# A change to a kernel

A Trainium2 kernel in raw Bass. Each change is traced through the code before it is run; then its result is given, and at the end why.

## The inputs

From the reference program:

~~~python
kernel_name = 'mk_gnn_preln_d4_gnn_r8_69f7ee'
~~~

The reference program's inputs, by name, type and shape:

~~~text
x: float32 [12500, 64]
src: int32 [200000]
dst: int32 [200000]
edge_attr_16: float32 [200000, 16]
edge_type_8: int32 [200000]
edge_weight: float32 [200000]
edge_weight1: float32 [200000, 1]
node_type_4: int32 [12500]
L0_gnn_Wk: float32 [4, 64, 64]
L0_gnn_Wq: float32 [4, 64, 64]
L0_gnn_Wv: float32 [4, 64, 64]
L0_gnn_Wa: float32 [4, 64, 64]
L0_gnn_rel_att: float32 [4, 8, 16, 16]
L0_gnn_rel_msg: float32 [4, 8, 16, 16]
L0_gnn_rel_pri: float32 [4, 8]
L1_gnn_Wa: float32 [64, 64]
L1_gnn_att_w: float32 [128, 1]
L1_gnn_Wg: float32 [64, 64]
L1_gnn_gate_w: float32 [192, 1]
L2_gnn_coeff: float32 [64, 4]
L3_gnn_W1: float32 [144, 64]
L3_gnn_b1: float32 [64]
L3_gnn_W2: float32 [144, 64]
L3_gnn_b2: float32 [64]
L3_gnn_W3: float32 [144, 64]
L3_gnn_b3: float32 [64]
~~~

## The kernel

This version passes the check below. Parts that the changes do not touch are left out, as marked.

~~~python
from contextlib import ExitStack
import numpy as np
import concourse.bass as bass
from concourse import mybir
ALU = mybir.AluOpType
ACT = mybir.ActivationFunctionType
AX = mybir.AxisListType.X
F32 = mybir.dt.float32
BF16 = mybir.dt.bfloat16
F16 = mybir.dt.float16
I32 = mybir.dt.int32
U32 = mybir.dt.uint32
P = 128
N = 12500
E = 200000
D = 64
# ... lines 17 to 24 left out
assert 0 < REST < T
CN = 46
J = -(-E // (P * CN)) * CN
NCN = J // CN
C = 23
NC = J // C
assert NC * C == J
EP = P * J
LAST = E - (P - 1) * J
assert NC % 2 == 0 and 0 < LAST < J and T % 2 == 0
C1 = C + 1
HF = D // 2
GRP = 14
assert T % GRP == 0
# ... lines 39 to 48 left out
assert STAT <= P and J % STEP == 0 and RING % STEP == 0
# ... lines 50 to 66 left out
assert PART * PARTS > P * T and 2 * (SEGS + 1) <= 512
def wait(eng, sem, value):
    if isinstance(value, int) and value <= 0:
        return
    eng.wait_ge(sem, value)
    if not isinstance(value, int) and eng is CARRIER.get("sync"):
        eng.sem_inc(CARRIER["passed"], 1)
CARRIER = {}
def loop(eng, count, body):
    body(0)
    with eng.Fori(1, count) as i:
        body(i)
def unroll(count, body):
    for i in range(count):
        body(i)
def sl(i, scale, offset, size):
    start = i * scale + offset
    return slice(start, start + size) if isinstance(start, int) else bass.ds(start, size)
class Gnn:
    pass
def bc(ap, shape):
    return ap.to_broadcast(shape)
def alloc(nc, ctx):
# ... lines 90 to 96 left out
    g.keep = sb("keep", [P, J])
    g.pen = sb("pen", [P, J])
    g.pre = sb("pre", [P, J])
    g.src = sb("src", [P, J], I32)
    g.spread = sb("spread", [P, J])
    g.first = sb("first", [P, 1], I32)
    g.fix = sb("fix", [P, 1], I32)
    g.start_i = sb("start_i", [P, T], I32)
    g.end_i = sb("end_i", [P, T], I32)
# ... lines 106 to 130 left out
    g.end_tab = dram("end_tab", [NP, 1], I32)
    g.dst_tab = dram("dst_tab", [P * SEGS, SEG], I32)
    g.q_tab = dram("q_tab", [NP, D])
    g.q_start = dram("q_start", [EP + NP, D])
    g.s_tab = dram("s_tab", [NP, 1])
    g.s_start = dram("s_start", [EP + NP, 1])
# ... lines 137 to 139 left out
    g.rows0 = dram("rows0", [EP + P + 1, R0])
    g.rows1 = dram("rows1", [EP + P + 1, R1])
    g.rows3 = dram("rows3", [EP + P + 1, R3])
    g.rows3b = dram("rows3b", [EP + P + 1, D])
# ... lines 144 to 158 left out
def view(g, at, *shape, dt=F32):
    n = int(np.prod(shape))
    if dt in (BF16, F16):
        ap = g.arena[:, at:at + -(-n // 2)].bitcast(dt)[:, 0:n]
        end = at + -(-n // 2)
    else:
        ap = g.arena[:, at:at + n]
        end = at + n
        if dt != F32:
            ap = ap.bitcast(dt)
    assert end <= ARENA, end
    if len(shape) == 2:
        ap = ap.rearrange("p (a b) -> p a b", b=shape[1])
    if len(shape) == 3:
        ap = ap.rearrange("p (a b c) -> p a b c", b=shape[1], c=shape[2])
    return ap, end
def kept_dst(g):
    return view(g, ARENA - JP, JP, dt=I32)[0]
# ... lines 177 to 180 left out
    xs, at = view(g, at, GRP, D)
    mean, at = view(g, at, GRP)
    var, at = view(g, at, GRP)
    return (xs, mean, var), at
def norm_cols(nc, dve, g, i, bufs, s_n, s_root):
    v = nc.vector
    xs, mean, var = bufs
    cols, full = sl(i, GRP, 0, GRP), [P, GRP, D]
# ... lines 189 to 193 left out
    v.tensor_tensor(g.H[:, cols, :], g.X[:, cols, :], mean.unsqueeze(2).to_broadcast(full), ALU.subtract)\
# ... lines 195 to 204 left out
    v.scalar_tensor_tensor(out=g.H[:, cols, :], in0=g.H[:, cols, :], scalar=0.0,
                           in1=var.unsqueeze(2).to_broadcast(full), op0=ALU.max, op1=ALU.mult).then_inc(s_n, 1)
# ... lines 207 to 209 left out
def first_phase(nc, ctx, g, a):
    sem = lambda n: new_sem(nc, ctx, "fp_" + n)
    s_pad, s_din, s_xin, s_ein, s_w, s_wlate, s_wconv, s_zero = map(sem, (
# ... lines 213 to 219 left out
    s_start, s_look, s_d, s_one = map(sem, ("starts", "ends_stored", "d", "types"))
    s_win = pool_sem(g, "windows")
    s_lkd = pool_sem(g, "looked")
    s_scat = pool_sem(g, "scattered")
    s_st = [sem("stored0"), sem("stored1")]
    GROUP = 8
    TWOS = T // 2
    PER = GROUP // 2
    FULL = T // GROUP
    TAIL = T - FULL * GROUP
    assert T % 2 == 0 and PER % 2 == 0 and TAIL == 2
# ... lines 231 to 242 stand in the diff
    sq = q
    hm, at = view(g, at, GROUP, NT * D)
# ... lines 245 to 249 left out
    zeros, at = view(g, at, J)
    prev, at = view(g, at, 1, dt=I32)
    ty, at = view(g, at, T, dt=I32)
    tyf, at = view(g, at, T)
    ht[1], _ = view(g, at, 4 * P)
    att, at = view(g, at, ET, D)
    pri, at = view(g, at, ET)
    waT, at = view(g, at, 2 * D)
    vecs, at = view(g, at, 8)
    a2cols, at = view(g, at, P)
    steps_at = at
    steps, at = view(g, at, PART * PARTS, dt=BF16)
    attT, _ = view(g, at, ET, D)
    iota_i, at = view(g, at, PART, dt=I32)
    iota_h, at = view(g, at, PART, dt=F16)
# ... lines 265 to 267 left out
    begin_i, at = view(g, at, PARTS, dt=I32)
    begin, at = view(g, at, PARTS)
    heads, at = view(g, at, 1)
    limits, at = view(g, at, PARTS)
    bits, at = view(g, at, SEGS, dt=I32)
    samp, at = view(g, at, 2, S1, dt=BF16)
    delta, at = view(g, at, 2, S1, dt=BF16)
    dm, at = view(g, at, P)
    dm_b, at = view(g, at, P, dt=BF16)
    node_i, at = view(g, at, T1, dt=I32)
    node, at = view(g, at, T1)
    row, at = view(g, at, T1)
    inner_seg, at = view(g, at, T1)
    seg_i, at = view(g, at, T1, dt=I32)
    position, at = view(g, at, T1)
    part_i, at = view(g, at, 1, dt=I32)
    part, at = view(g, at, 1)
    look, at = view(g, at, 1, dt=I32)
    f, at = view(g, at, 8)
    dst_all = kept_dst(g)
    dst = dst_all[:, 0:J]
    assert at <= ARENA - JP, at
    window, over = view(g, steps_at, T1, SEG, dt=I32)
    window_l, over = view(g, over, T1, SEG, dt=BF16)
    tb[1], over = view(g, over, 2, ET, 2 * D)
    assert over <= steps_at + PART * PARTS // 2 + PART + -(-PART // 2)
    src, idx8 = g.src[:, :], g.spread[:, :].bitcast(I32)
# ... lines 295 to 301 stand in the diff
        ps_t = bank("turn")
        ps_k = [bank(f"kv{b}") for b in range(2)]
        ps_b = [[bank(f"tab{b}{k}") for k in range(2)] for b in range(2)]
# ... lines 305 to 310 left out
        def _(sp):
# ... lines 312 to 317 left out
            sp.wait_ge(s_pad, 1)
            edges_in(dst, a["dst"], s_din)
            sp.wait_ge(s_pad, 3)
# ... lines 321 to 326 left out
            sp.dma_start(g.dst_tab.rearrange("(p s) k -> p (s k)", p=P), dst_all).then_inc(s_dst, 16)
            sp.wait_ge(s_pad, 4)
            load(prev[1:P, :], a["dst"][0:(P - 1) * J].rearrange("(p j) -> p j", j=J)[:, J - 1:J], s_ein, slow=True)
            for buf, flat in ((src, a["src"]), (idx8, a["edge_type_8"]),
                              (g.pre[:, :], a["edge_weight1"].rearrange("e one -> (e one)"))):
                edges_in(buf, flat, s_ein)
            sp.wait_ge(s_pad, 5)
            sp.dma_start(g.s_start[0:EP, :].rearrange("(p j) a -> p (j a)", p=P), zeros).then_inc(s_zero, 16)
# ... lines 335 to 357 stand in the diff
                load(g.Wz[0:D, k, :], wk[0:D, :], s_wconv)
                load(g.Wt[0:D, k, :], wk[D:2 * D, :], s_wconv)
                to = g.Wz if k else g.Wt
                load(to[D:D + ED, k, :], wk[2 * D:2 * D + ED, :], s_wconv)
# ... lines 362 to 370 stand in the diff
            for b in range(2):
                wait(sp, s_st[b], 16 * ((TWOS + 1 - b) // 2))
        @block.gpsimd
        def _(pool):
# ... lines 375 to 380 left out
            pool.affine_select(out=g.ident[:, :], in_=g.ident[:, :], compare_op=ALU.not_equal, fill=1.0,
                               base=0, pattern=[[-1, P]], channel_multiplier=1).then_inc(s_const, 1)
            pool.wait_ge(s_const, 6)
            pool.affine_select(out=dm, in_=g.ident[:, :], compare_op=ALU.not_equal, fill=-1.0,
                               base=1, pattern=[[-1, P]], channel_multiplier=1).then_inc(s_const, 1)
            pool.wait_ge(s_dst, 16)
            pool.wait_ge(s_seg, 1)
            for t in range(T1):
                pool.indirect_dma_start(out=window[:, t, :], out_offset=None, in_=g.dst_tab,
# ... lines 390 to 396 stand in the diff
                    pool.indirect_dma_start(out=look, out_offset=None, in_=g.end_tab,
                                            in_offset=bass.IndirectOffsetOnAxis(ap=g.first[:, 0:1].bitcast(U32), axis=0))\
                        .then_inc(s_lkd, 16)
                pool.wait_ge(s_q, t // 2 + 1)
                pool.indirect_dma_start(out=g.q_start, out_offset=bass.IndirectOffsetOnAxis(ap=g.start_i[:, t:t + 1].bitcast(U32), axis=0),
# ... lines 402 to 404 left out
        def _(act):
            def load(out, in_, signal=s_w, slow=False):
                act.dma_start(out, in_, allow_slow_non_contiguous=slow).then_inc(signal, 16)
            for k in range(NT):
                r = slice(k % 2 * D, k % 2 * D + D)
# ... lines 410 to 412 left out
            act.wait_ge(s_pad, 2)
            for h in range(H):
                r = slice(h * HS, h * HS + HS)
# ... lines 416 to 418 left out
                load(pri[r, :], a["L0_gnn_rel_pri"][h:h + 1, :].to_broadcast([HS, ET]))
            for k in range(NT):
                for half in (slice(0, D), slice(D, P)):
                    load(g.Wout[half, k * D:k * D + D], a["L0_gnn_Wa"][k], s_wlate)
            gw = a["L1_gnn_gate_w"]
            for r in (slice(0, D), slice(D, P)):
# ... lines 425 to 430 left out
            load(g.w2row[:, :], gw[D:2 * D, :].rearrange("d one -> one d").to_broadcast([P, D]), s_wlate, slow=True)
# ... lines 432 to 434 left out
            root(0, slice(0, EARLY))
# ... lines 436 to 439 left out
            def copy_kv(i, y):
# ... lines 441 to 444 left out
                nc.scalar.copy(q[:, sl(i, GROUP, 2 * y, 2), :].rearrange("p a f -> p (a f)"), ps_k[b][:, 2 * P:3 * P])\
# ... lines 446 to 454 left out
            def body(i, n, left=TWOS):
                for x in range(n // 2):
                    if x == 2 and isinstance(i, int) and i == 1:
                        root(1, slice(EARLY, T))
                    if x + 2 < left:
                        copy_turned(i, x + 2)
                    if x + 1 < left:
                        copy_kv(i, x + 1)
                    copy_tab(i, x)
# ... lines 464 to 472 stand in the diff
        @block.tensor
        def _(pe):
# ... lines 475 to 520 left out
            def relate(i, y):
# ... lines 522 to 524 left out
                for z in range(2):
                    for k in range(2):
                        r = slice(k * D, k * D + D)
# ... lines 528 to 530 left out
            def body(i, n, left=TWOS):
                for x in range(n // 2):
                    if x + 2 < left:
                        turn(i, x + 2)
                    if x + 1 < left:
                        project(i, x + 1)
                    if isinstance(i, int) and i == 0 and x == 0:
                        pe.wait_ge(s_wrel, 1)
                        pe.wait_ge(s_less, len(RUNS))
                    relate(i, x)
# ... lines 541 to 548 stand in the diff
            pe.wait_ge(s_all, 4)
            pe.wait_ge(s_wlate, 16 * 19)
            nc.tensor.transpose(ps_w[:, 0:P], g.allT[:, :], g.ident[:, :])
# ... lines 552 to 557 left out
        def _(dve):
# ... lines 559 to 561 left out
            v.memset(dst[96:P, LAST:J], N).then_inc(s_pad, 1)
            v.memset(att, 0.0)
            v.memset(g.Wrel[:, :, :], 0.0).then_inc(s_pad, 1)
            v.memset(ty[96:P, REST:T], 0)
            v.memset(g.X[96:P, REST:T, :], 0.0).then_inc(s_pad, 1)
            v.memset(src[96:P, LAST:J], 0)
            v.memset(idx8[96:P, LAST:J], 0)
            v.memset(g.pre[96:P, LAST:J], 0.0).then_inc(s_pad, 1)
# ... lines 570 to 581 left out
            v.tensor_scalar(bits, heads_of, 2 ** 14 - P, None, ALU.bitwise_and).then_inc(s_prep, 1)
# ... lines 583 to 587 left out
            v.tensor_scalar(bits, heads_of, P - 1, None, ALU.bitwise_and).then_inc(s_d, 1)
# ... lines 589 to 592 left out
            dve.wait_ge(s_prep, 3)
            for c in range(PARTS):
                v.tensor_scalar(steps[:, c * PART:c * PART + PART], iota_h, limits[:, c:c + 1], None, ALU.is_gt)
            dve.wait_ge(s_diff, 1)
            v.tensor_copy(delta.rearrange("p k s -> p (k s)"), ps_s[:, 0:2 * S1]).then_inc(s_oh, 1)
            v.memset(zeros, 0.0).then_inc(s_pad, 1)
            def count_less(n):
                ts = RUNS[n]
                v.tensor_reduce(inner_seg[:, ts[0]:ts[-1] + 1], less[n % 2][:, 0:len(ts), :], AX, ALU.add).then_inc(s_taken, 1)
            for n, ts in enumerate(RUNS):
                k = len(ts)
# ... lines 604 to 606 left out
                v.tensor_tensor(less[n % 2][:, 0:k, :], samples[n % 2][:, 0:k, 0:SEGS],
                                node[:, ts[0]:ts[-1] + 1].unsqueeze(2).to_broadcast([P, k, SEGS]), ALU.is_lt).then_inc(s_less, 1)
# ... lines 609 to 625 left out
            def norm_mean(n, ts):
# ... lines 627 to 630 left out
                v.tensor_tensor(g.H[:, ts, :], g.X[:, ts, :], mean[:, ts].unsqueeze(2).to_broadcast(full), ALU.subtract)\
# ... lines 632 to 639 left out
            def norm_end(n, ts):
# ... lines 641 to 644 left out
                v.scalar_tensor_tensor(out=g.H[:, ts, :], in0=g.H[:, ts, :], scalar=0.0,
                                       in1=rstd[:, ts].unsqueeze(2).to_broadcast(full), op0=ALU.max, op1=ALU.mult)\
                 .then_inc(s_n, 1)
                dve.wait_ge(s_n, NORM_OPS * n + 8)
            def body(i, n):
                wait(dve, s_tr, i * PER)
                v.tensor_tensor(hm[:, 0:n, :].rearrange("p a (k f) -> p a k f", k=NT),
                                g.H[:, sl(i, GROUP, 0, n), :].unsqueeze(2).to_broadcast([P, n, NT, D]),
                                g.onehot_type[:, sl(i, GROUP, 0, n), :].unsqueeze(3).to_broadcast([P, n, NT, D]),
                                ALU.mult).then_inc(s_hm, 1)
            dve.wait_ge(s_xin, 16 * 6)
            v.tensor_copy(tyf, ty).then_inc(s_one, 1)
            early, rest = slice(0, EARLY), slice(EARLY, T)
# ... lines 658 to 668 left out
            body(0, GROUP)
# ... lines 670 to 675 left out
            body(1, GROUP)
# ... lines 677 to 679 left out
            body(2, GROUP)
            dve.wait_ge(s_ein, 16 * 10)
            v.tensor_tensor(g.keep[:, 0:1], dst[:, 0:1], prev, ALU.is_equal)
            v.tensor_tensor(g.keep[:, 1:J], dst[:, 1:J], dst[:, 0:J - 1], ALU.is_equal).then_inc(s_all, 1)
            v.scalar_tensor_tensor(out=idx8, in0=src, scalar=float(ET), in1=idx8, op0=ALU.mult, op1=ALU.add)
            dve.wait_ge(s_all, 1)
            v.tensor_scalar(g.pen[:, :], g.keep[:, :], 1.0, BIG, ALU.subtract, ALU.mult)
            v.tensor_reduce(f[:, 7:8], g.keep[:, :], AX, ALU.min).then_inc(s_all, 1)
# ... lines 688 to 694 stand in the diff
            dve.wait_ge(s_d, 5)
            v.tensor_reduce(inner_seg, window_l, AX, ALU.add).then_inc(s_d, 1)
# ... lines 697 to 699 left out
            v.tensor_tensor(g.deg[:, :], position[:, 1:T1], position[:, 0:T], ALU.subtract).then_inc(s_d, 1)
            v.tensor_scalar(node, node, float(EP), None, ALU.add)
            v.tensor_scalar(ends, position[:, 1:T1], 1.0 + EP, None, ALU.subtract).then_inc(s_d, 1)
# ... lines 703 to 705 left out
            v.tensor_tensor(start, position[:, 0:T], node[:, 0:T], ALU.subtract).then_inc(s_d, 1)
            dve.wait_ge(s_d, 10)
            v.tensor_tensor(ends, ends, has, ALU.mult)
            v.tensor_tensor(start, start, has, ALU.mult).then_inc(s_d, 1)
# ... lines 710 to 716 stand in the diff
            v.tensor_copy(f[:, 0:1], look)
            v.tensor_scalar(f[:, 1:2], part, float(J), float(J), ALU.mult, ALU.add)
            v.tensor_scalar(f[:, 2:3], part, 1.0 + EP, None, ALU.add).then_inc(s_d, 1)
            dve.wait_ge(s_d, 12)
            v.tensor_tensor(f[:, 3:4], f[:, 0:1], f[:, 1:2], ALU.is_lt)
            v.tensor_tensor(f[:, 4:5], f[:, 0:1], f[:, 2:3], ALU.subtract).then_inc(s_d, 1)
            dve.wait_ge(s_d, 13)
            v.tensor_tensor(f[:, 5:6], f[:, 3:4], g.keep[:, 0:1], ALU.mult).then_inc(s_d, 1)
# ... lines 725 to 730 left out
            v.tensor_copy(a2cols[0:D, :], vecs[0:D, 1:2].to_broadcast([D, P]))
# ... lines 732 to 734 left out
            v.tensor_scalar(g.penT[:, :], g.allT[:, :], 1.0, BIG, ALU.subtract, ALU.mult)
# ... lines 736 to 739 left out
def gather_columns(pool, table, idx, rows, s_gath, s_rows):
    for c in range(NC):
# ... lines 742 to 748 left out
def store_rows(eng, i, b, rows, width, out, s_rows, s_stored):
    wait(eng, s_rows, i * 2 + (b + 1))
    dest = rows[0:EP, :].rearrange("(p j) f -> p j f", p=P)[:, sl(i, 2 * C, b * C, C), 0:width]
# ... lines 752 to 756 left out
def attention_edges_phase(nc, ctx, g):
    sem = lambda n: new_sem(nc, ctx, "ae_" + n)
    s_init, s_qt, s_qe, s_prod, s_score, s_max, s_diff, s_args, s_exp, s_half, s_second, s_wtd, s_rows = map(sem, (
        "init", "q_taken", "q_spread", "products", "scores", "maxima", "diffs", "exp_args", "exps", "first_half",
        "second_exps", "weighted", "rows"))
    s_qin, s_st, s_copied, s_chained, s_cm, s_qc = map(sem, ("q_in", "stored", "copied", "chained", "carried", "q_carried"))
# ... lines 763 to 768 stand in the diff
        kvr[b], at = view(g, at, C, 2 * D)
    qin, at = view(g, at, C, D)
    out, at = view(g, at, C, R0)
    qt, at = view(g, at, D, C1)
    mix, at = view(g, at, D, C1)
    a_, at = view(g, at, C, H)
    args_flat, at = view(g, at, 2 * C1 * H)
# ... lines 776 to 781 stand in the diff
    with nc.psum_tensor("ae_keep", [P, HF * C1], F32) as keep, nc.psum_tensor("ae_work", [P, HF * C1], F32) as work, \
            nc.psum_tensor("ae_prob", [P, C, H], F32) as prob_t, nc.Block() as block:
        prob = prob_t[:, :, :]
        keeps = keep[:, :].rearrange("p (f j) -> p f j", j=C1)
# ... lines 786 to 793 left out
        def _(sp):
            for c in range(NC):
                wait(sp, s_qt, c)
                sp.dma_start(qin, q_rows[:, c * C:c * C + C, :]).then_inc(s_qin, 16)
# ... lines 798 to 800 left out
            wait(sp, s_copied, NC)
            sp.dma_start(dest[:, (NC - 1) * C:NC * C, 0:R0], out).then_inc(s_st, 16)
            wait(sp, s_st, 16 * NC)
        @block.scalar
        def _(act):
            def take(c):
# ... lines 807 to 813 stand in the diff
                                            args[:, 0, :, h0:h0 + HH].rearrange("p j h -> p h j").unsqueeze(2)
                                            .to_broadcast([P, HH, HS, C1]), ACT.Exp)
            act.wait_ge(s_init, 1)
            take(0)
            for c in range(NC):
# ... lines 819 to 824 left out
                if c + 1 < NC:
# ... lines 826 to 830 left out
        def _(dve):
            v = nc.vector
            v.memset(keeps[:, :, 0], 0.0)
# ... lines 834 to 839 stand in the diff
            v.tensor_copy(qt[:, :, 0], mixes[:, 0:D]).then_inc(s_init, 1)
            dve.wait_ge(s_init, 2)
            v.memset(mix[:, :, 0], 0.0).then_inc(s_init, 1)
            dve.wait_ge(s_init, 3)
            for c in range(NC):
                b, cols = c % 2, slice(c * C, c * C + C)
# ... lines 846 to 851 left out
                for x in range(2):
                    n = 2 * c + x + 1
                    fs = slice(x * HF, x * HF + HF)
                    wait(dve, s_prod, n - 1)
                    wait(dve, s_qc, n - 1)
# ... lines 857 to 862 stand in the diff
                    v.tensor_tensor(kv[:, :, fs], kv[:, :, fs], works[:, :, 1:C1].rearrange("p f j -> p j f"), ALU.mult)\
                     .then_inc(s_prod, 1)
# ... lines 865 to 876 left out
                v.tensor_tensor(args[:, 0, 1:C1], g.pen[:, cols].unsqueeze(2).to_broadcast([P, C, H]),
                                out[:, :, D + H:R0], ALU.subtract)
                v.tensor_tensor(args[:, 1, 1:C1], a_, out[:, :, D + H:R0], ALU.subtract).then_inc(s_diff, 1)
# ... lines 880 to 886 left out
                v.tensor_tensor(mix[:, :, 1:C1].rearrange("p (h d) j -> p j h d", h=H),
                                kv[:, :, D:2 * D].rearrange("p j (h d) -> p j h d", h=H),
                                prob.unsqueeze(3).to_broadcast([P, C, H, HS]), ALU.mult).then_inc(s_wtd, 1)
# ... lines 890 to 904 left out
def carry_phase(nc, ctx, g, tag, rows, width, last, soft, peak=None):
    sem = lambda n: new_sem(nc, ctx, tag + "_" + n)
    s_v, s_pe, s_a, s_put = map(sem, ("v", "pe", "a", "put"))
    s_row = pool_sem(g, "fixed_rows")
    at = ARENA - 13 * (P + 2)
    bufs = []
    for _ in range(11):
        x, at = view(g, at, P + 1)
# ... lines 913 to 915 left out
    with nc.psum_tensor(tag + "_t", [P, 512], F32) as ps, nc.psum_tensor(tag + "_b", [P, 512], F32) as pb, \
# ... lines 917 to 928 left out
        def spread_maxima(v, to, of):
            for m, f, k in maxima:
                if m is None:
                    ins = v.memset(to[:, f:f + k], 0.0)
                else:
                    ins = v.tensor_copy(to[:, f:f + k], of[:, m:m + 1].to_broadcast([P, k]))
# ... lines 935 to 960 left out
        def _(dve):
# ... lines 962 to 975 left out
            v.tensor_tensor(decay[0:count, 0:P], g.penT[0:count, :], carry_m[0:count, 1:P + 1], ALU.subtract)\
# ... lines 977 to 980 left out
            v.tensor_tensor(own[0:count, 0:P], ps[0:count, P:2 * P], carry_m[0:count, 1:P + 1], ALU.subtract)\
# ... lines 982 to 994 left out
            v.tensor_tensor(back_m[:, 0:count], pb[:, 0:count], top[:, 0:count], ALU.subtract).then_inc(s_v, 1)
            v.tensor_tensor(row_rep[:, 0:count], row_rep[:, 0:count], top[:, 0:count], ALU.subtract)\
# ... lines 997 to 1005 left out
def attention_end_phase(nc, ctx, g, agg):
    sem = lambda n: new_sem(nc, ctx, "ao_" + n)
# ... lines 1008 to 1016 left out
    at = T * R0
    sel, at = view(g, at, GRP, NT * D)
# ... lines 1019 to 1023 left out
    den, at = view(g, at, GRP, H)
    upd, at = view(g, at, GRP, D)
    dots, at = view(g, at, GRP, D)
    norm, at = norm_buffers(g, at)
    s2 = g.small[:, 6, :]
    TWOS = [range(y, min(y + 2, HALF)) for y in range(0, HALF, 2)]
    THREES = [range(y, min(y + 3, HALF)) for y in range(0, HALF, 3)]
    FOURS = [range(y, min(y + 4, HALF)) for y in range(0, HALF, 4)]
    assert len(TWOS) == 2 * len(FOURS) == 4 and len(THREES) == 3
# ... lines 1033 to 1036 left out
    with ExitStack() as inner:
        bank = lambda n: inner.enter_context(nc.psum_tensor("ao_" + n, [P, 512], F32))
# ... lines 1039 to 1067 left out
        def _(dve):
            v = nc.vector
            def take(i):
                cols = slice(i * GRP, i * GRP + GRP)
# ... lines 1072 to 1079 left out
                v.tensor_tensor(msg[i % 2].rearrange("p t (h d) -> p t h d", h=H),
                                agg[:, cols, 0:D].rearrange("p t (h d) -> p t h d", h=H),
                                den.unsqueeze(3).to_broadcast([P, GRP, H, HS]), ALU.mult).then_inc(s_msg, 1)
            def give(i):
                cols = slice(i * GRP, i * GRP + GRP)
                for z, ys in enumerate(TWOS):
                    dve.wait_ge(s_mm, i * len(TWOS) + z + 1)
                    k = len(ys)
                    for b in range(2):
                        tiles = slice(2 * ys[0] + b, 2 * ys[-1] + b + 1, 2)
                        types = g.onehot_type[:, i * GRP + 2 * ys[0] + b:i * GRP + 2 * ys[-1] + b + 1:2, :]
                        ins = v.tensor_tensor(sel[:, tiles, :].rearrange("p t (k f) -> p t k f", k=NT),
                                              ps_o[b][z % 2][:, 0:k * NT * D].rearrange("p (t k f) -> p t k f", k=NT, f=D),
                                              types.unsqueeze(3).to_broadcast([P, k, NT, D]), ALU.mult)
# ... lines 1094 to 1103 left out
                v.tensor_tensor(dots, g.H[:, cols, :], g.a2row[:, :].unsqueeze(1).to_broadcast([P, GRP, D]), ALU.mult)\
# ... lines 1105 to 1155 left out
        def _(pe):
# ... lines 1157 to 1161 left out
            def out_of_group(i):
# ... lines 1163 to 1166 left out
                for u, ys in enumerate(FOURS):
                    n = turn_of_message(i, u)
                    pe.wait_ge(s_ht, n + 1)
                    for y in ys:
# ... lines 1171 to 1173 left out
                        for b in range(2):
                            r = slice(b * D, b * D + D)
# ... lines 1176 to 1179 left out
            def rows_of_group(i):
# ... lines 1181 to 1183 left out
                for w, ys in enumerate(THREES):
# ... lines 1185 to 1189 left out
                    for slot, y in enumerate(ys):
                        for b in range(2):
                            r = slice(b * D, b * D + D)
# ... lines 1193 to 1220 left out
def gated_edges_phase(nc, ctx, g):
    sem = lambda n: new_sem(nc, ctx, "ge_" + n)
# ... lines 1223 to 1227 left out
    at = 0
# ... lines 1229 to 1231 left out
    out, at = view(g, at, C, R1)
    peak, at = view(g, at, D, C1)
    mix, at = view(g, at, D, C1)
    e, at = view(g, at, C)
    u, at = view(g, at, C)
    args, at = view(g, at, 2, C1)
    wts, at = view(g, at, C)
    ends, at = view(g, at, 2, 3)
# ... lines 1240 to 1242 left out
    fv, at = view(g, at, 1)
    dest = g.rows1[0:EP, :].rearrange("(p j) f -> p j f", p=P)
    with nc.psum_tensor("ge_pen", [P, HF * C1], F32) as pen_flat, nc.psum_tensor("ge_decay", [P, HF * C1], F32) as decay_flat, \
            nc.psum_tensor("ge_small", [P, 2, C], F32) as few, nc.Block() as block:
# ... lines 1247 to 1257 left out
        def _(sp):
            sp.wait_ge(g.s_scattered, 16 * T)
            sp.dma_start(g.spread[:, :], g.s_start[0:EP, :].rearrange("(p j) a -> p (j a)", p=P)).then_inc(s_sin, 16)
            for c in range(NC):
                wait(sp, s_copied, c + 1)
                sp.dma_start(dest[:, c * C:c * C + C, 0:R1], out).then_inc(s_st, 16)
            wait(sp, s_st, 16 * NC)
        @block.scalar
        def _(act):
            act.wait_ge(s_init, 1)
            for c in range(NC):
                cols = slice(c * C, c * C + C)
                wait(act, s_rows, c)
                nc.scalar.copy(pens[:, :, 1:C1], g.pen[:, cols].unsqueeze(1).to_broadcast([P, HF, C]))
                nc.scalar.copy(pre, g.pre[:, cols]).then_inc(s_flags, 1)
                act.wait_ge(s_args, c + 1)
                nc.scalar.activation(decays, args[:, 0].unsqueeze(1).to_broadcast([P, HF, C1]), ACT.Exp)
# ... lines 1275 to 1282 left out
        def _(dve):
# ... lines 1284 to 1292 left out
            v.tensor_tensor_scan(out=g.spread[:, :], data0=g.keep[:, :], data1=g.spread[:, :], initial=fv,
# ... lines 1294 to 1297 left out
            for c in range(NC):
                b = c % 2
                r, cols = rin[b], slice(c * C, c * C + C)
# ... lines 1301 to 1310 left out
                v.tensor_tensor(peak[:, :, 1:C1].rearrange("p f j -> p j f"), r[:, :, D:2 * D],
                                pre.unsqueeze(2).to_broadcast([P, C, D]), ALU.mult).then_inc(s_x, 1)
# ... lines 1313 to 1324 left out
                v.tensor_tensor(args[:, 0, 1:C1], pen, out[:, :, M], ALU.subtract)
                v.tensor_tensor(args[:, 1, 1:C1], e, out[:, :, M], ALU.subtract).then_inc(s_diff, 1)
# ... lines 1327 to 1334 left out
                v.tensor_tensor_scan(out=out[:, :, U], data0=g.keep[:, cols], data1=u,
                                     initial=old[:, 1:2], op0=ALU.mult, op1=ALU.add)
                dve.wait_ge(s_exp, c + 1)
                v.tensor_tensor(mix[:, :, 1:C1].rearrange("p f j -> p j f"), r[:, :, 0:D],
                                prob.unsqueeze(2).to_broadcast([P, C, D]), ALU.mult).then_inc(s_wtd, 1)
# ... lines 1340 to 1349 left out
def gated_end_phase(nc, ctx, g, a, agg):
    sem = lambda n: new_sem(nc, ctx, "po_" + n)
    s_v, s_a, s_n, s_root, s_g, s_gsum = map(sem, ("v", "a", "norm", "root", "g", "g_sums"))
    s_pad, s_load, s_tabd, s_sin, s_w, s_prep = map(sem, ("pad", "load", "tabd", "spread_in", "w", "prepared"))
# ... lines 1354 to 1363 left out
    at = T * R1
    prod, at = view(g, at, GRP, D)
    rden, at = view(g, at, GRP)
    deg1, at = view(g, at, GRP)
    mean, at = view(g, at, GRP)
    gate, at = view(g, at, GRP)
    norm, at = norm_buffers(g, at)
    early = at
    at = early
    hi, at = view(g, at, J)
    lo, at = view(g, at, J, dt=BF16)
    w6, at = view(g, at, J)
    iota_hi, at = view(g, at, HOT, dt=F16)
    iota_lo, at = view(g, at, LOW, CN, dt=BF16)
    second, at = view(g, at, D)
    mask, at = view(g, at, GRP)
    fv, at = view(g, at, 1)
    one, at = view(g, at, 1)
# ... lines 1382 to 1386 left out
    quot, at = view(g, 0, J)
    near_q, at = view(g, at, J)
    assert at <= early
    ring, at = view(g, 0, RING, HOT, dt=BF16)
    hot_lo, piece, left = ([None] * 2 for _ in range(3))
    for b in range(2):
        hot_lo[b], at = view(g, at, LOW, CN, dt=BF16)
        piece[b], at = view(g, at, PIECES, CN, dt=BF16)
        left[b], at = view(g, at, 3, CN)
    second_wide, at = view(g, at, 2 * P, CN, dt=BF16)
    assert at <= early
# ... lines 1398 to 1400 left out
    assert P * CN <= T * D
    at = 0
    u_sb, at = view(g, at, GROUPS, P)
# ... lines 1404 to 1408 left out
    def group(n):
        return slice(n * GRP, n * GRP + GRP)
    def u_of(x):
        return ps_u[0:STAT, x, 0:half].rearrange("k (m s) -> k s m", s=GROUPS)
    with ExitStack() as inner:
        bank = lambda n: inner.enter_context(nc.psum_tensor("po_" + n, [P, 512], F32))
# ... lines 1415 to 1443 left out
        def _(sp):
            wait(sp, s_pad, 1)
# ... lines 1446 to 1450 left out
            row = lambda k: co[:, k:k + 1].rearrange("f one -> one f").to_broadcast([GRP, D])
# ... lines 1452 to 1461 left out
            sp.dma_start(g.spread[:, :], g.s_start[0:EP, :].rearrange("(p j) a -> p (j a)", p=P)).then_inc(s_sin, 16)
# ... lines 1463 to 1468 left out
        def _(act):
# ... lines 1470 to 1473 left out
            def pieces(c, i):
                b, cols = c % 2, slice(c * CN, c * CN + CN)
                if i == 0:
                    act.wait_ge(s_d, min(c, 1) + 1)
                    wait(act, s_stat, c - 1)
                    for k in range(3):
                        ins = nc.scalar.copy(piece[b][:, k, :], data[k][:, cols])
                else:
                    act.wait_ge(s_left, 2 * c + i)
                    ins = nc.scalar.copy(piece[b][:, 3 * i:3 * i + 3, :], left[i - 1][:, :, :])
# ... lines 1484 to 1556 left out
        def _(dve):
# ... lines 1558 to 1560 left out
            v.memset(second, 0.0).then_inc(s_pad, 1)
            def body(i):
                cols = slice(i * GRP, i * GRP + GRP)
                done = lambda n: dve.wait_ge(s_v, i * OPS + n)
                dve.wait_ge(s_end[i], 16 * GRP)
                v.tensor_tensor(prod, agg[:, cols, D + 3:R1],
                                g.w2row[:, :].unsqueeze(1).to_broadcast(full), ALU.mult)
                v.tensor_scalar(rden, agg[:, cols, D], 1e-30, None, ALU.max)
                v.tensor_scalar(deg1, g.deg[:, cols], 1.0, None, ALU.max).then_inc(s_v, 1)
                done(1)
                v.tensor_reduce(gate, prod, AX, ALU.add)
                v.reciprocal(rden, rden)
                v.reciprocal(deg1, deg1).then_inc(s_v, 1)
                done(2)
                v.tensor_tensor(mean, agg[:, cols, D + 1], deg1, ALU.mult)
                v.tensor_tensor(gate, gate, g.small[:, 7, cols], ALU.add).then_inc(s_v, 1)
                done(3)
                v.tensor_tensor(gate, gate, mean, ALU.add).then_inc(s_v, 1)
                done(4)
                v.tensor_scalar(gate, gate, -1.0, 88.0, ALU.mult, ALU.min).then_inc(s_v, 1)
                dve.wait_ge(s_a, i + 1)
                v.tensor_scalar(gate, gate, 1.0, None, ALU.add).then_inc(s_v, 1)
                done(6)
                v.reciprocal(gate, gate).then_inc(s_v, 1)
                done(7)
                v.tensor_tensor(gate, gate, rden, ALU.mult).then_inc(s_v, 1)
                done(8)
                v.tensor_tensor(agg[:, cols, 0:D], agg[:, cols, 0:D], gate.unsqueeze(2).to_broadcast(full), ALU.mult)\
                 .then_inc(s_v, 1)
                done(9)
                v.tensor_tensor(g.X[:, cols, :], g.X[:, cols, :], agg[:, cols, 0:D], ALU.add).then_inc(s_v, 1)
                done(10)
                norm_cols(nc, dve, g, i, norm, s_n, s_root)
                dve.wait_ge(s_n, (i + 1) * NORM_OPS)
                v.tensor_reduce(gs[:, cols], g.H[:, cols, :], AX, ALU.add).then_inc(s_gsum, 1)
            for i in range(GROUPS):
                body(i)
# ... lines 1598 to 1601 left out
            v.tensor_copy(iota_lo, g.iota[:, 0:LOW].unsqueeze(2).to_broadcast([P, LOW, CN])).then_inc(s_prep, 1)
# ... lines 1603 to 1605 left out
            v.tensor_scalar(hi, near_q, ROUND, None, ALU.subtract).then_inc(s_prep, 1)
# ... lines 1607 to 1615 left out
            v.tensor_reduce(mask[0:STAT, :], g.ident[0:STAT, 0:STAT].rearrange("p (m l) -> p l m", l=GRP), AX, ALU.add)
            v.tensor_tensor(second[0:STAT, :], second[0:STAT, :], g.spread_poly[0:STAT, 0:D], ALU.add).then_inc(s_prep, 1)
            dve.wait_ge(s_prep, 9)
            v.tensor_tensor(g.spread_poly[0:STAT, :].rearrange("p (l f) -> p l f", f=D),
                            mask[0:STAT, :].unsqueeze(2).to_broadcast([STAT, GRP, D]),
                            second[0:STAT, :].unsqueeze(1).to_broadcast([STAT, GRP, D]), ALU.mult).then_inc(s_prep, 1)
            def lows(c):
                wait(dve, s_stat, c - 1)
                cols = slice(c * CN, c * CN + CN)
                v.tensor_tensor(hot_lo[c % 2], iota_lo, lo[:, cols].unsqueeze(1).to_broadcast([P, LOW, CN]),
                                ALU.is_equal).then_inc(s_hot_lo, 1)
            def leave(c, i):
                b, cols = c % 2, slice(c * CN, c * CN + CN)
                dve.wait_ge(s_piece, 3 * c + i)
                if i == 1:
                    for k in range(3):
                        ins = v.tensor_tensor(left[0][:, k, :], data[k][:, cols], piece[b][:, k, :], ALU.subtract)
                else:
                    ins = v.tensor_tensor(left[1], left[0], piece[b][:, 3:6, :], ALU.subtract)
                ins.then_inc(s_left, 1)
            def stationary(c):
# ... lines 1637 to 1640 left out
                for x in range(2):
                    ins = v.tensor_tensor(stat[b][x], hot_lo[b][:, x * GRP:x * GRP + GRP, :].unsqueeze(1)
                                          .to_broadcast([P, PIECES, GRP, CN]),
                                          piece[b].unsqueeze(2).to_broadcast([P, PIECES, GRP, CN]), ALU.mult)
# ... lines 1645 to 1662 left out
            for cols in (slice(0, CN), slice(CN, J)):
                v.tensor_tensor_scan(out=g.spread[:, cols], data0=g.keep[:, cols], data1=g.spread[:, cols], initial=before,
# ... lines 1665 to 1690 left out
            def centre(n):
# ... lines 1692 to 1702 left out
                v.tensor_tensor(g.H[:, tiles, :], x, mu[:, tiles].unsqueeze(2).to_broadcast([P, k, D]), ALU.subtract)\
# ... lines 1704 to 1721 left out
def units_of(sizes):
# ... lines 1723 to 1727 left out
    assert first == T
    return units
def conv_layer(nc, ctx, g, a, k, out_rows):
    sem = lambda n: new_sem(nc, ctx, f"cv{k}_" + n)
# ... lines 1732 to 1740 left out
    s_blank, s_pair = sem("pair_blank"), sem("pair_in")
# ... lines 1742 to 1749 left out
    at = 0
# ... lines 1751 to 1753 left out
    rows, at = view(g, at, C, width)
    for b in range(2):
        ea[b], at = view(g, at, C, ED)
    chain, at = view(g, at, width, C1)
    z, at = view(g, at, T, D)
# ... lines 1759 to 1764 left out
    carry, at = view(g, at, P + 1)
    row, at = view(g, at, width)
    cat, at = view(g, at, T, K_T)
    last = rows[:, C - 1, :]
    dest = table_rows[0:EP, :].rearrange("(p j) f -> p j f", p=P)
# ... lines 1770 to 1772 left out
    with ExitStack() as inner:
        bank = lambda n, w=512: inner.enter_context(nc.psum_tensor(f"cv{k}_{n}", [P, w], F32))
        keep = bank("keep", HF * C1)
        keeps = keep[:, :].rearrange("p (f j) -> p f j", j=C1)
# ... lines 1777 to 1780 left out
        def _(pool):
            gather_columns(pool, g.tab3, g.src, rin, s_gath, s_in)
            fix = bass.IndirectOffsetOnAxis(ap=g.fix[:, 0:1].bitcast(U32), axis=0)
            pool.wait_ge(s_st, 16 * NC)
# ... lines 1785 to 1795 left out
        def _(sp):
            def load_attrs(c):
                b = c % 2
                cols = slice(c * C, c * C + C)
# ... lines 1800 to 1804 left out
            if paired:
                wait(sp, s_blank, 1)
                for half in (slice(0, D), slice(D, P)):
# ... lines 1808 to 1812 left out
            for c in range(NC):
                wait(sp, s_in, c + 1)
                if k == 0 and c + 2 < NC:
# ... lines 1816 to 1840 left out
        def _(act):
            def take(c):
                b, cols = c % 2, slice(c * C, c * C + C)
                act.wait_ge(s_init, 2)
                wait(act, s_rows, c)
                nc.scalar.copy(keeps[:, :, 1:C1], g.keep[:, cols].unsqueeze(1).to_broadcast([P, HF, C])).then_inc(s_flags, 1)
# ... lines 1847 to 1875 left out
            for c in range(NC):
# ... lines 1877 to 1902 left out
        def _(pe):
# ... lines 1904 to 1917 left out
            pe.wait_ge(s_copied, NC)
# ... lines 1919 to 1959 left out
        def _(dve):
            v = nc.vector
            if paired:
                v.memset(g.Wkv[:, k - 1, :], 0.0).then_inc(s_blank, 1)
# ... lines 1964 to 1969 left out
            for c in range(NC):
                dve.wait_ge(s_flags, c + 1)
                dve.wait_ge(s_in, c + 1)
                for f0 in range(0, width, HF):
                    f1 = min(f0 + HF, width)
                    part = flat[:, f0 * C1:f1 * C1]
                    ins = v.tensor_tensor_scan(out=part, data0=keep[:, 0:(f1 - f0) * C1], data1=part, initial=0.0,
# ... lines 1977 to 1981 left out
            if k == 0:
                dve.wait_ge(s_st, 16 * NC)
# ... lines 1984 to 1991 left out
            for q, tiles in enumerate(units):
                cols = slice(tiles.start, tiles.stop)
# ... lines 1994 to 2046 left out
~~~

## The check

Each version is built for the chip and then run in the instruction-level simulator with its race detector on. The run must end, and the outputs must be finite and agree with the reference within bounds. A version can fail by a data race, a semaphore race, a deadlock, NaN or inf, wrong values, a read of memory that it has not written, or a refusal by the build. The simulator fills memory that was never written with NaN and refuses most reads of bytes that still belong to an earlier tile. The race detector takes semaphore waits and drains, with what follows from them, as order. Queue order serves between TensorE's matmuls and transposes, except in the row-tile case below; on another engine it does not order a compute instruction's write after an earlier compute instruction's read, whatever the distance. It also counts as data races, when nothing orders them, two engines on one PSUM bank and 32-partition quadrant, reads included; two matmuls from different row tiles of one tiling mode into one bank and quadrant; and two Pool instructions in which different Q7 cores both read or both write the same 16 partitions, the cores being counted from each operand's start partition. A wait on an engine's compute instruction covers its earlier compute instructions. Most reads of SBUF or PSUM bytes last written under another tensor's name are refused, padding included.

## Change 1, to the kernel above

~~~diff
--- before.py
+++ after.py
@@ -231,12 +231,8 @@
     T1 = T + 1
     TEN = 10
     RUNS = [range(t, min(t + TEN, T1)) for t in range(0, T1, TEN)]
-    MIDDLE = FULL // 2
+    MIDDLE = FULL // 2 + 1
     EARLY = 2 * GROUP
-    BLANKS = D
-    AHEAD = 16
-    FILLED = (BLANKS - AHEAD) // GROUP
-    assert AHEAD + FILLED * GROUP == BLANKS and FILLED < MIDDLE + 2
     S1 = SEGS + 1
     at = 0
     q, at = view(g, at, T, D)
@@ -295,7 +291,6 @@
     mean, var, rstd, ends, start, has = (g.small[:, k, :] for k in (0, 1, 2, 3, 6, 7))
     tab = g.tab0.rearrange("(p t e) c -> t p (e c)", t=T, e=ET)
     q_tab = g.q_tab.rearrange("(p t) f -> p t f", t=T)
-    blanks = g.q_start[0:EP, :].rearrange("(p j) f -> p (j f)", p=P).rearrange("p (b w) -> p b w", w=J)
     last = slice(P - 1, P)
     with ExitStack() as inner:
         bank = lambda n: inner.enter_context(nc.psum_tensor("fp_" + n, [P, 512], F32))
@@ -335,23 +330,14 @@
             for rows, width in ((g.rows0, R0), (g.rows1, R1), (g.rows3, R3), (g.rows3b, D)):
                 sp.dma_start(rows[EP:EP + P, :], zeros[:, 0:width]).then_inc(s_zero, 16)
                 sp.dma_start(rows[EP + P:EP + P + 1, :], zeros[0:1, 0:width]).then_inc(s_zero, 16)
-            def blank(piece):
-                sp.dma_start(blanks[:, piece, :], zeros.unsqueeze(1).to_broadcast([P, 2, J])).then_inc(s_zero, 16)
-            for n in range(0, AHEAD, 2):
-                blank(slice(n, n + 2))
-            def body(i, n, filling=False):
+            def body(i, n):
                 for x in range(n // 2):
                     wait(sp, s_tca, i * PER + (x + 1))
                     sp.dma_start(tab[sl(i, GROUP, 2 * x, 2), :, :].rearrange("a p n -> p a n"),
                                  tb[x % 2].rearrange("p a e c -> p a (e c)")).then_inc(s_st[x % 2], 16)
-                    if filling:
-                        blank(sl(i, GROUP, AHEAD + 2 * x, 2))
                 wait(sp, s_q, i * PER + n // 2)
                 sp.dma_start(q_tab[:, sl(i, GROUP, 0, n), :], q[:, sl(i, GROUP, 0, n), :]).then_inc(s_qdone, 16)
-            body(0, GROUP, filling=True)
-            with sp.Fori(1, FILLED) as i:
-                body(i, GROUP, filling=True)
-            with sp.Fori(FILLED, MIDDLE + 2) as i:
+            for i in range(MIDDLE + 1):
                 body(i, GROUP)
             for k in range(3):
                 wk = a[f"L3_gnn_W{k + 1}"]
@@ -362,9 +348,10 @@
                 load(to[D + ED:K17, k, :], a[f"L3_gnn_b{k + 1}"].rearrange("(a f) -> a f", a=1), s_wconv)
             wait(sp, s_start, 2)
             sp.dma_start(g.end_tab.rearrange("(p t) a -> p (t a)", t=T), g.end_i[:, :]).then_inc(s_look, 16)
-            with sp.Fori(MIDDLE + 2, FULL) as i:
+            for i in range(MIDDLE + 1, FULL):
                 body(i, GROUP)
             body(FULL, TAIL)
+            wait(sp, s_zero, 16 * 9)
             wait(sp, s_look, 16)
             wait(sp, s_wconv, 16 * 12)
             wait(sp, s_qdone, 16 * (FULL + 1))
@@ -390,7 +377,6 @@
                                         in_offset=bass.IndirectOffsetOnAxis(ap=seg_i[:, t:t + 1].bitcast(U32), axis=0))\
                     .then_inc(s_win, 16)
             pool.wait_ge(s_start, 2)
-            pool.wait_ge(s_zero, 16 * (9 + BLANKS // 2))
             for t in range(T):
                 if t == GROUP * (MIDDLE + 2):
                     pool.wait_ge(s_look, 16)
@@ -464,9 +450,7 @@
             copy_turned(0, 0)
             copy_turned(0, 1)
             copy_kv(0, 0)
-            body(0, GROUP)
-            body(1, GROUP)
-            with act.Fori(2, FULL - 1) as i:
+            for i in range(FULL - 1):
                 body(i, GROUP)
             body(FULL - 1, GROUP, left=TWOS - (FULL - 1) * PER)
             body(FULL, TAIL, left=TWOS - FULL * PER)
@@ -541,8 +525,7 @@
             turn(0, 0)
             turn(0, 1)
             project(0, 0)
-            body(0, GROUP)
-            with pe.Fori(1, FULL - 1) as i:
+            for i in range(FULL - 1):
                 body(i, GROUP)
             body(FULL - 1, GROUP, left=TWOS - (FULL - 1) * PER)
             body(FULL, TAIL, left=TWOS - FULL * PER)
@@ -688,7 +671,7 @@
             v.memset(g.allT[:, :], 0.0).then_inc(s_all, 1)
             dve.wait_ge(s_all, 3)
             v.tensor_scalar(g.allT[:, :], g.allT[:, :], f[:, 7:8], None, ALU.add).then_inc(s_all, 1)
-            with dve.Fori(3, MIDDLE) as i:
+            for i in range(3, MIDDLE):
                 body(i, GROUP)
             dve.wait_ge(s_win, 16 * T1)
             v.tensor_tensor(window_l, window, node.unsqueeze(2).to_broadcast([P, T1, SEG]), ALU.is_lt).then_inc(s_d, 1)
@@ -710,7 +693,7 @@
             dve.wait_ge(s_d, 11)
             v.tensor_tensor(g.start_i[:, :], start, node[:, 0:T], ALU.add).then_inc(s_start, 1)
             v.tensor_scalar(g.end_i[:, :], ends, float(EP), None, ALU.add).then_inc(s_start, 1)
-            with dve.Fori(MIDDLE, FULL) as i:
+            for i in range(MIDDLE, FULL):
                 body(i, GROUP)
             body(FULL, TAIL)
             dve.wait_ge(s_lkd, 16)
@@ -763,6 +746,7 @@
     s_gath = [pool_sem(g, f"gathered{b}") for b in range(2)]
     s_first = pool_sem(g, "first")
     s_flags, s_den = sem("flags"), sem("weights")
+    s_starts, s_masked = sem("starts_marked"), sem("q_masked")
     at = 0
     kvr = [None] * 2
     for b in range(2):
@@ -776,6 +760,8 @@
     args = args_flat.rearrange("p (a b h) -> p a b h", a=2, h=H)
     wts, at = view(g, at, C, H)
     ends, at = view(g, at, 2, 2 * H)
+    starts, at = view(g, at, J, dt=I32)
+    bits_of_q = qin.bitcast(I32)
     q_rows = g.q_start[0:EP, :].rearrange("(p j) f -> p j f", p=P)
     dest = g.rows0[0:EP, :].rearrange("(p j) f -> p j f", p=P)
     HH = H // 2
@@ -807,7 +793,7 @@
                 cols = slice(c * C, c * C + C)
                 wait(act, s_prod, 2 * c)
                 nc.scalar.copy(keeps[:, :, 1:C1], g.keep[:, cols].unsqueeze(1).to_broadcast([P, HF, C])).then_inc(s_flags, 1)
-                act.wait_ge(s_qin, 16 * (c + 1))
+                act.wait_ge(s_masked, c + 1)
                 nc.scalar.copy(qt[:, :, 1:C1], qin.rearrange("p j f -> p f j")).then_inc(s_qt, 1)
             def decays(h0):
                 return nc.scalar.activation(works.rearrange("p (h d) j -> p h d j", h=HH),
@@ -834,6 +820,13 @@
             v.memset(args[:, 0, 0, :], -BIG)
             v.memset(ends[:, 1, 0:H], 0.0)
             v.memset(ends[:, 1, H:2 * H], -BIG).then_inc(s_init, 1)
+            v.tensor_scalar(starts, g.keep[:, :], 1.0, None, ALU.subtract).then_inc(s_starts, 1)
+            def mask(c):
+                dve.wait_ge(s_qin, 16 * (c + 1))
+                v.tensor_tensor(bits_of_q, bits_of_q, starts[:, c * C:c * C + C].unsqueeze(2).to_broadcast([P, C, D]),
+                                ALU.bitwise_and).then_inc(s_masked, 1)
+            dve.wait_ge(s_starts, 1)
+            mask(0)
             dve.wait_ge(s_init, 1)
             qts, mixes = (x.rearrange("p f j -> p (f j)") for x in (qt, mix))
             dve.wait_ge(s_first, 16)
@@ -857,6 +850,8 @@
                     v.tensor_tensor_scan(out=work[:, :], data0=keep[:, :], data1=qts[:, x * HF * C1:(x + 1) * HF * C1],
                                          initial=0.0, op0=ALU.mult, op1=ALU.add).then_inc(s_qe, 1)
                     if x == 0:
+                        if c + 1 < NC:
+                            mask(c + 1)
                         dve.wait_ge(s_gath[b], (c // 2 + 1) * 16 * C)
                     dve.wait_ge(s_qe, n)
                     v.tensor_copy(qt[:, fs, 0], works[:, :, C]).then_inc(s_qc, 1)
~~~

### Trace

1. Hunks in order.
   - `MIDDLE` becomes `FULL // 2 + 1`. `BLANKS`, `AHEAD`, `FILLED` and the view `blanks` go.
   - sync: `blank` and its `s_zero` increments go. The table loop becomes `range(MIDDLE + 1)`, then `range(MIDDLE + 1, FULL)`. A final `wait(sp, s_zero, 16 * 9)` is added.
   - gpsimd: the wait on `s_zero` before the scatters goes.
   - scalar, tensor, vector: `Fori` loops become Python loops.
   - attention edges: semaphores `s_starts`, `s_masked`; arena tile `starts`; view `bits_of_q`; `mask(c)` on vector; `take` waits on `s_masked`.

2. Numbers. The one-hot columns span T tiles with `T % 14 == 0` and P*T above 12500, so T = 98, FULL = 12, TAIL = 2, PER = 4, TWOS = 49. `MIDDLE` goes from 6 to 7. J = 34 * 46 = 1564, EP = 200192, C = 23, NC = 68.

3. Does the sync loop still cover every group once? `range(8)` gives groups 0 to 7, `range(8, 12)` gives 8 to 11, then `body(FULL, TAIL)` gives the tail. Before, 0, then 1 to 5, then 6 and 7, then 8 to 11. The split before the `end_tab` store is the same. In the last full group `wait(sp, s_tca, 44 + x + 1)` reaches 48, and the tail asks 49. The final waits on `s_qdone` (16 * 13) and `s_st` are untouched.

4. Could the moved middle deadlock? Vector issues groups 3 to 6 before it computes starts, formerly 3 to 5. Group 6 waits `s_tr` at 24, so it needs the relation work of groups 0 to 4 and of the first pair of group 5, which needs table stores only up to group 4. Sync stores groups 0 to 7 before it waits on `s_start`, and the stores that vector's group 6 needs do not depend on starts. Sync's group 7 needs vector's `body(7)`, which follows both `s_start` increments in program order, and vector waits for nothing of sync there beyond table drain. No cycle in the printed waits.

5. gpsimd now looks up at t = 8 * 9 = 72, below 98, so the gather is issued. Its wait on `s_look` depends on sync after group 7 and `s_start` at 2. Scatters 64 to 71 need `s_q` up to 36, given by scalar's copies, which do not wait on the scatters in any printed line. Vector's `s_lkd` wait comes after `body(FULL, TAIL)`. It closes.

6. Unrolled scalar loop: i = 0 to 10, then `FULL - 1` with left = 49 - 44 = 5, then `FULL` with left = 1. The test `isinstance(i, int) and i == 1` still fires once. On tensor, `i == 0 and x == 0` fires once. `sl` and `wait` accept integers. `wait` no longer adds to `CARRIER["passed"]` from these sync waits; any reader of that semaphore is left out and cannot be judged.

7. Removed zero ordering. The remaining `s_zero` DMAs are one for `s_start` and four tables times two, 9 in all, so 16 * 9 is the exact total. The scatters write `q_start`, which no zero DMA touches any more, so the removed wait protects nothing there. The `zeros` tile stays live until the final sync wait, before the phase ends.

8. Who now writes the unscattered rows of `q_start[0:EP]`? Nobody. A start edge gets its q row by the scatter at `position`; all other rows stay unwritten, NaN in the simulator. The DMA into `qin` moves those bytes. Are they used? `mask` ANDs them with `starts` before `take` copies anything.

9. Value of `starts`: `keep` is 1.0 or 0.0, minus 1 gives 0 or -1, converted to int32 as 0 or all ones. So a start edge keeps its bits and any other becomes +0.0, the blank's value. The Trainium skill's page "DVE: scalar operands, raw-bit mode, write accounting and state across instructions" says bitwise AND is exact on the 32-bit lane with raw bits, so NaN patterns vanish. Both inputs and the output are int32 in SBUF, a legal form. `starts` is written by arithmetic, not by a bitwise op, and -1 is exact in fp32.

10. Does every `keep == 0` edge have a scattered row? `keep` is 0 exactly where dst changes from the previous edge. Each node with edges scatters to its first position. The padding edges carry dst = N = 12500, itself among the P*T = 12544 node slots, with degree 192, so its start row at 200000 is scattered too. Node 0 or the first present node starts at edge 0; the fill of `prev` on partition 0 is left out. If it differs from dst there, keep is 0. A partition starting in mid-node takes the `s_first` gather as its carry, as before, and masked column 1 holds 0.

11. Order around `qin`. `mask(c)` waits `s_qin` 16 * (c + 1). Scalar waits `s_masked` c + 1, then copies and adds to `s_qt`. Sync's next load waits `s_qt`. So DMA write, vector read-write, scalar read, next DMA write form a chain for c = 0 and 33; at c = 67 it ends with the scalar read. `mask` calls: one before the loop, then c + 1 for c = 0 to 66, 68 in all; scalar's last ask is 68.

12. Can `mask(c + 1)` inside trip c wait for ever? It needs load c + 1, hence `s_qt` at c + 1, from `take(c)`, which waits `s_prod` 2c and `s_masked` c + 1, both earlier than trip c's scan. Sync may also wait in left-out lines for the copy of the previous chunk before that load. The mix scan uses shared PSUM `work`, which trip c's q scan overwrites, so the previous chunk's chain must be over before the mask; its copy follows. The exact line is left out. At c = 67 the guard skips the mask.

13. Vector neighbours: `starts` is followed by `wait_ge(s_starts, 1)` before `mask(0)`. The AND reads and writes the same addresses element by element in one instruction. Later masks read the same `starts`, never rewritten. The mask in trip c touches neither `work` nor `qt`, so the copies after `s_qe` are unaffected.

14. Space: the old tiles sum to about 13,100 words with H at most 8, plus 1564 makes about 14,700. The gated end phase alone takes T * R1 with R1 = 131, 12,838 words, plus further tiles above 5,000 in the same arena. The new tile fits. `starts` may cover old bytes, but is wholly written before use.

15. Weighing. The riskiest access is the float DMA that carries unwritten DRAM rows into `qin`; the integer AND under `s_masked` erases them before any arithmetic, and this closes it provided the check does not object to the transport itself. Left-out sync and scalar lines carry a smaller risk. The forecast is that the version passes.

Verdict before the run: it passes the check (chance of passing: 66 in 100).

### Result

The version produced NaN or inf.

~~~text
NonfiniteError: q_start has 176384 nan elements, 93.61413043478261%
~~~

## Why change 1 failed

Another version passed the same check. Against the failing version (the hunks that bear on the fault; 6 others are left out):

~~~diff
--- before.py
+++ after.py
@@ -233,6 +234,10 @@
     RUNS = [range(t, min(t + TEN, T1)) for t in range(0, T1, TEN)]
     MIDDLE = FULL // 2 + 1
     EARLY = 2 * GROUP
+    BLANKS = D
+    AHEAD = 24
+    FILLED = (BLANKS - AHEAD) // GROUP
+    assert AHEAD + FILLED * GROUP == BLANKS and FILLED < MIDDLE + 1
     S1 = SEGS + 1
     at = 0
     q, at = view(g, at, T, D)
@@ -291,6 +296,7 @@
     mean, var, rstd, ends, start, has = (g.small[:, k, :] for k in (0, 1, 2, 3, 6, 7))
     tab = g.tab0.rearrange("(p t e) c -> t p (e c)", t=T, e=ET)
     q_tab = g.q_tab.rearrange("(p t) f -> p t f", t=T)
+    blanks = g.q_start[0:EP, :].rearrange("(p j) f -> p (j f)", p=P).rearrange("p (b w) -> p b w", w=J)
     last = slice(P - 1, P)
     with ExitStack() as inner:
         bank = lambda n: inner.enter_context(nc.psum_tensor("fp_" + n, [P, 512], F32))
@@ -325,20 +331,26 @@
             for buf, flat in ((src, a["src"]), (idx8, a["edge_type_8"]),
                               (g.pre[:, :], a["edge_weight1"].rearrange("e one -> (e one)"))):
                 edges_in(buf, flat, s_ein)
-            sp.wait_ge(s_pad, 5)
+            sp.wait_ge(s_blank, 1)
             sp.dma_start(g.s_start[0:EP, :].rearrange("(p j) a -> p (j a)", p=P), zeros).then_inc(s_zero, 16)
             for rows, width in ((g.rows0, R0), (g.rows1, R1), (g.rows3, R3), (g.rows3b, D)):
                 sp.dma_start(rows[EP:EP + P, :], zeros[:, 0:width]).then_inc(s_zero, 16)
                 sp.dma_start(rows[EP + P:EP + P + 1, :], zeros[0:1, 0:width]).then_inc(s_zero, 16)
-            def body(i, n):
+            def blank(piece):
+                sp.dma_start(blanks[:, piece, :], zeros.unsqueeze(1).to_broadcast([P, 2, J])).then_inc(s_zero, 16)
+            for n in range(0, AHEAD, 2):
+                blank(slice(n, n + 2))
+            def body(i, n, filling=False):
                 for x in range(n // 2):
                     wait(sp, s_tca, i * PER + (x + 1))
                     sp.dma_start(tab[sl(i, GROUP, 2 * x, 2), :, :].rearrange("a p n -> p a n"),
                                  tb[x % 2].rearrange("p a e c -> p a (e c)")).then_inc(s_st[x % 2], 16)
+                    if filling:
+                        blank(sl(i, GROUP, AHEAD + 2 * x, 2))
                 wait(sp, s_q, i * PER + n // 2)
                 sp.dma_start(q_tab[:, sl(i, GROUP, 0, n), :], q[:, sl(i, GROUP, 0, n), :]).then_inc(s_qdone, 16)
             for i in range(MIDDLE + 1):
-                body(i, GROUP)
+                body(i, GROUP, filling=i < FILLED)
             for k in range(3):
                 wk = a[f"L3_gnn_W{k + 1}"]
                 load(g.Wz[0:D, k, :], wk[0:D, :], s_wconv)
@@ -377,6 +389,7 @@
                                         in_offset=bass.IndirectOffsetOnAxis(ap=seg_i[:, t:t + 1].bitcast(U32), axis=0))\
                     .then_inc(s_win, 16)
             pool.wait_ge(s_start, 2)
+            pool.wait_ge(s_zero, 16 * (9 + BLANKS // 2))
             for t in range(T):
                 if t == GROUP * (MIDDLE + 2):
                     pool.wait_ge(s_look, 16)
@@ -793,7 +802,7 @@
                 cols = slice(c * C, c * C + C)
                 wait(act, s_prod, 2 * c)
                 nc.scalar.copy(keeps[:, :, 1:C1], g.keep[:, cols].unsqueeze(1).to_broadcast([P, HF, C])).then_inc(s_flags, 1)
-                act.wait_ge(s_masked, c + 1)
+                act.wait_ge(s_qin, 16 * (c + 1))
                 nc.scalar.copy(qt[:, :, 1:C1], qin.rearrange("p j f -> p f j")).then_inc(s_qt, 1)
             def decays(h0):
                 return nc.scalar.activation(works.rearrange("p (h d) j -> p h d j", h=HH),
@@ -820,13 +829,6 @@
             v.memset(args[:, 0, 0, :], -BIG)
             v.memset(ends[:, 1, 0:H], 0.0)
             v.memset(ends[:, 1, H:2 * H], -BIG).then_inc(s_init, 1)
-            v.tensor_scalar(starts, g.keep[:, :], 1.0, None, ALU.subtract).then_inc(s_starts, 1)
-            def mask(c):
-                dve.wait_ge(s_qin, 16 * (c + 1))
-                v.tensor_tensor(bits_of_q, bits_of_q, starts[:, c * C:c * C + C].unsqueeze(2).to_broadcast([P, C, D]),
-                                ALU.bitwise_and).then_inc(s_masked, 1)
-            dve.wait_ge(s_starts, 1)
-            mask(0)
             dve.wait_ge(s_init, 1)
             qts, mixes = (x.rearrange("p f j -> p (f j)") for x in (qt, mix))
             dve.wait_ge(s_first, 16)
@@ -850,8 +852,6 @@
                     v.tensor_tensor_scan(out=work[:, :], data0=keep[:, :], data1=qts[:, x * HF * C1:(x + 1) * HF * C1],
                                          initial=0.0, op0=ALU.mult, op1=ALU.add).then_inc(s_qe, 1)
                     if x == 0:
-                        if c + 1 < NC:
-                            mask(c + 1)
                         dve.wait_ge(s_gath[b], (c // 2 + 1) * 16 * C)
                     dve.wait_ge(s_qe, n)
                     v.tensor_copy(qt[:, fs, 0], works[:, :, C]).then_inc(s_qc, 1)
~~~

The removed `blank` DMAs were the only writers of most rows of `q_start[0:EP]`. What remains is `indirect_dma_start(out=g.q_start, ...)`, one row per node start. `sp.dma_start(qin, q_rows[:, c * C:c * C + C, :])` then copies every row.

The message fits that read. One chunk holds 128 * 23 * 64 = 188416 elements, and 176384 of them are 93.614 %. In rows, 2756 of 2944 are unwritten and 188 are written, close to one start per 16 edges (200000 over 12500 nodes). The message names no instruction; a `qin` load is likely, and the first load is the likely one. The deciding rule comes from the message together with the stated NaN fill: a DMA source holding NaN is already an error, so `ALU.bitwise_and` in `mask` comes too late.

The repair restores `blank`, the view and counts behind it, and `pool.wait_ge(s_zero, 16 * (9 + BLANKS // 2))`, which puts the zeros before the scatters. This cures the unwritten read, and `mask` goes. The change of sync's wait from `s_pad` to `s_blank` is not the cure; the line that raises `s_blank` is not printed.

On a chip, not run, the printed code suggests only the checker objects. The copy moves bytes, and the skill page on DVE raw-bit mode makes AND exact, so leftover bytes become +0.0.

The trace in hindsight. Step 8 had the fault in hand: "all other rows stay unwritten, NaN in the simulator. The DMA into `qin` moves those bytes." It then asked only whether arithmetic used them. Step 15 passed the access "provided the check does not object to the transport itself", an assumption no step tested. Step 9's algebra is sound but concerns an instruction placed after the failing read.

The stated rules gave the warning: memory never written holds NaN, and a version fails by NaN or inf or by a read of memory that it has not written. With about one start per 16 edges, every chunk load meets that. The removed `blank` also showed that the passing code filled all of `q_start[0:EP]` before any read.

Step 12 also leaned on an ordering of the mix scan that no printed line shows; only the `s_qt`, `s_prod` and `s_masked` links it quotes were established.

To carry over. When a change drops the initial fill of a DRAM table and masks the garbage later, check the first DMA that reads the table: under this check, copying unwritten elements fails before any mask runs.
